# A change to a kernel

A Trainium2 kernel in raw Bass. Each change is traced through the code before it is run; then its result is given, and at the end why.

## The inputs

From the reference program:

~~~python
kernel_name = 'mk_xattn_ffn_d2_seqx_r8_8129e5'
~~~

The reference program's inputs, by name, type and shape:

~~~text
x: float32 [4, 256, 128]
ctx_1024: float32 [4, 512, 128]
mask_1x1xSxS2_ik0: int32 [1, 1, 256, 512]
L0_xattn_Wv: float32 [128, 128]
L0_xattn_Wk: float32 [128, 128]
L0_xattn_Wq: float32 [128, 128]
L0_xattn_Wo: float32 [128, 128]
L0_xattn_bo: float32 [128]
L0_ffn_attn_mask: bool [512, 512]
L0_ffn_Wg: float32 [128, 16]
L0_ffn_Wq: float32 [16, 128, 64]
L0_ffn_bq: float32 [16, 64]
L0_ffn_Wkv: float32 [16, 128, 128]
L0_ffn_bkv: float32 [16, 128]
L0_ffn_Wo: float32 [16, 64, 128]
L0_ffn_bo: float32 [128]
L0_ffn_ln_g: float32 [128]
L0_ffn_ln_b: float32 [128]
L1_xattn_w_q: float32 [128, 128]
L1_xattn_b_q: float32 [128]
L1_xattn_w_k: float32 [128, 128]
L1_xattn_b_k: float32 [128]
L1_xattn_w_v: float32 [128, 128]
L1_xattn_b_v: float32 [128]
L1_xattn_w_o: float32 [128, 128]
L1_xattn_b_o: float32 [128]
L1_ffn_w1: float32 [512, 128]
L1_ffn_conv_w: float32 [512, 1, 3]
L1_ffn_conv_b: float32 [512]
L1_ffn_w2: float32 [128, 512]
~~~

## The kernel

This version passes the check below. Parts that the changes do not touch are left out, as marked.

~~~python
import concourse.bass as bass
from concourse import mybir
from contextlib import ExitStack
B, S, D = 4, 256, 128
SK = 512
H, DH = 16, 8
HID = 512
QT, KT, CH = S // 128, SK // 128, HID // 128
HG = 4
NJ = H // HG
# ... lines 11 to 17 stand in the diff
AT_BLOCK = {lb: k for k, lb in enumerate(BLOCKS)}
UNITS = NB * NJ
STEPS = UNITS * KT
LEAD = 2
PER_BLOCK = NJ * KT
NP = 4
def schedule():
    at = {}
    def add(step, *task):
        at.setdefault(step, []).append(task)
    for k, (layer, b) in enumerate(BLOCKS):
        s = PER_BLOCK * k - 24
        old = AT_BLOCK.get((layer, b - 2))
# ... lines 31 to 92 stand in the diff
    add(3, "mask", 0, 0)
    add(5, "weight_mean", 0, 0)
    add(6, "quant_w", 0, 0)
    return at
TASKS = schedule()
FIRST, LAST = min(TASKS), max(max(TASKS), STEPS)
ORDER = [task for step in range(FIRST, LAST + 1) for task in TASKS.get(step, [])]
JOBS = ("proj_k", "x_t", "proj_q", "proj_v", "out_t", "heads_t", "proj_o", "xq_t", "spread_scale", "up",
        "hid_t", "hq_t", "down", "max_t", "weight_mean")
JOB = {task: n for n, task in enumerate(t for t in ORDER if t[0] in JOBS)}
NTH = {}
for _task in ORDER:
    NTH[_task] = sum(1 for t in NTH if t[0] == _task[0])
def build(nc, x, ctxT, projT, rows, cols, mask, maskT, w1T, conv, w2T, out):
# ... lines 107 to 110 left out
    BO0, GAMMA, BETA, BO1, BV1 = range(5)
# ... lines 112 to 114 left out
    with es:
        def sb(name, shape, dt=f32):
            return es.enter_context(nc.sbuf_tensor(name, shape, dt))
        def sem(name):
            return es.enter_context(nc.semaphore(name))
        res = sb("res", [128, B, QT, D])
        ctx_sb = sb("ctx_sb", [128, B, SK])
        proj = sb("proj", [128, 8, D])
        rows_sb = sb("rows_sb", [128, 5, D])
        cols_sb = sb("cols_sb", [128, 2])
        mask_i = sb("mask_i", [128, QT, SK], i32)
        maskT_i = sb("maskT_i", [128, KT, S], i32)
        w1_sb = sb("w1_sb", [128, HID])
        w2_sb = sb("w2_sb", [128, CH, D])
        conv_sb = sb("conv_sb", [128, CH, 4])
# ... lines 130 to 135 stand in the diff
        kst = [[kst_all[l][64 * i:64 * i + 64, :, :] for i in range(2)] for l in range(2)]
        qst = [[qst_all[l][64 * i:64 * i + 64, :, :] for i in range(2)] for l in range(2)]
        vst = [[sb(f"vst{l}{i}", [128, KT, H, 32]) for i in range(2)] for l in range(2)]
        mask_max = sb("mask_max", [128, QT, SK])
        mask_exp = sb("mask_exp", [128, KT, 2, S], bf16)
        masked = sb("masked", [128, 2, SK], bf16)
        k_f = sb("k_f", [128, SK])
        k_rest = sb("k_rest", [128, SK])
        k_parts = sb("k_parts", [128, 3, SK], bf16)
        q_f = sb("q_f", [128, S])
        q_rest = sb("q_rest", [128, S])
        q_parts = sb("q_parts", [128, 3, S], bf16)
# ... lines 148 to 150 left out
        max_rows = [sb(f"max_rows{i}", [2 * HG, S], bf16) for i in range(2)]
        probs = [sb(f"probs{i}", [128, HG, S]) for i in range(NP)]
        o_raw = sb("o_raw", [128, NJ, S])
        inv_den = sb("inv_den", [128, NJ, HG])
        o_heads = sb("o_heads", [128, QT, H, DH])
        o_t = sb("o_t", [128, S])
        bn = sb("bn", [128, QT, 6])
        moments = sb("moments", [128, QT, 2])
        var_eps = sb("var_eps", [128, QT])
        rstd = sb("rstd", [128, QT])
        xq = [sb(f"xq{l}", [128, QT, D]) for l in range(2)]
        z = sb("z", [128, QT, D])
        xf = sb("xf", [128, QT, D])
        x_t = sb("x_t", [128, S])
        w_sum = sb("w_sum", [128, 2])
        w_mean = sb("w_mean", [128, 2])
# ... lines 167 to 171 left out
        a_inv = sb("a_inv", [128, QT])
        a_scale = sb("a_scale", [128, QT])
        a_back = sb("a_back", [128, QT])
        a_tmp = sb("a_tmp", [128, QT, D])
        a_q = sb("a_q", [128, QT, D], bf16)
        back_diag = sb("back_diag", [128, QT, 128])
        a_t = sb("a_t", [128, S], bf16)
# ... lines 179 to 185 stand in the diff
        h_back = sb("h_back", [128, QT])
        h_tmp = sb("h_tmp", [128, QT, HID])
        h_q = sb("h_q", [128, QT, HID], bf16)
        h_t = sb("h_t", [128, QT, CH, 128], bf16)
        y_out = sb("y_out", [128, QT, D])
        st = [es.enter_context(nc.psum_tensor(f"st{i}", [128, HG, S], f32)) for i in range(2)]
        sm = [es.enter_context(nc.psum_tensor(f"sm{i}", [128, SK], f32)) for i in range(2)]
        pv = es.enter_context(nc.psum_tensor("pv", [128, 512], f32))
        side = es.enter_context(nc.psum_tensor("side", [128, 512], f32))
        side16 = side[:, :].bitcast(bf16)
        x_in = [sem(f"x_in{i}") for i in range(2)]
        ctx_in = [sem(f"ctx_in{i}") for i in range(2)]
        proj_in = sem("proj_in")
        small_in = sem("small_in")
        mask_in = sem("mask_in")
        ffn_in = sem("ffn_in")
        k_written, q_written = sem("k_written"), sem("q_written")
# ... lines 203 to 220 stand in the diff
            layer, b = BLOCKS[k]
            if t == 0 and layer == 0:
                eng.wait_ge(x_in[min(b, 1)], 16)
# ... lines 224 to 230 stand in the diff
        block = es.enter_context(nc.Block())
        @block.sync
        def _(sp):
            sp.dma_start(proj[:, :, :], projT).then_inc(proj_in, 16)
            sp.dma_start(ctx_sb[:, 0:1, :], ctxT[0:1].rearrange("b d k -> d b k")).then_inc(ctx_in[0], 16)
# ... lines 236 to 241 stand in the diff
                    if kind == "write_k":
                        sp.wait_ge(k_split, NTH[("split_k", k, 0)] + 1)
                        sp.dma_start(k_scratch[k].rearrange("p r c -> r p c"), k_parts[:, :, :]).then_inc(k_written, 16)
                    elif kind == "write_q":
                        sp.wait_ge(q_split, NTH[("split_q", k, 0)] + 1)
                        for part, (lo, n) in enumerate(((0, 3), (3, 2), (5, 1))):
                            sp.dma_start(q_scratch[k, lo:lo + n].rearrange("p r c -> r p c"),
                                         q_parts[:, part:part + 1, :].broadcast_to([128, n, S])).then_inc(q_written, 16)
                    elif kind == "read_k":
                        layer, b = BLOCKS[k]
# ... lines 252 to 260 stand in the diff
                                         k_scratch[k, 0:n].rearrange("p (d h) c -> (p d) h c", d=DH)).then_inc(kq_read[k], 16)
                    elif kind == "read_q":
                        layer, b = BLOCKS[k]
                        old = AT_BLOCK.get((layer, b - 2))
                        if old is not None:
                            sp.wait_ge(st_filled, PER_BLOCK * (old + 1))
                        sp.wait_ge(q_written, 48 * (NTH[("write_q", k, 0)] + 1))
                        sp.dma_start(qst[layer][b % 2][0:6 * DH, :, :],
                                     q_scratch[k].rearrange("p (d h) c -> (p d) h c", d=DH)).then_inc(kq_read[k], 16)
                    elif kind == "max_t":
                        layer, b = BLOCKS[k // NJ]
                        j = k % NJ
                        sp.wait_ge(emptied, JOB[task] + 1)
# ... lines 274 to 276 left out
                    elif kind == "store":
                        _, b = BLOCKS[k]
                        sp.wait_ge(emptied, JOB[("down", k, 0)] + 1)
                        sp.dma_start(out[b].rearrange("(t p) d -> p t d", p=128), y_out[:, :, :]).then_inc(stored, 16)
            sp.wait_ge(stored, 16 * B)
        @block.gpsimd
        def _(pool):
            chain = [0]
            def link(ins):
# ... lines 286 to 291 stand in the diff
            pool.wait_ge(g_step, 1)
            chain[0] = 1
            link(nc.gpsimd.affine_select(out=id32[:, :], in_=id32[:, :], compare_op=ALU.not_equal, fill=1.0,
                                         base=0, pattern=[[-1, 128]], channel_multiplier=1))
# ... lines 296 to 307 stand in the diff
            for step in range(FIRST, LAST + 1):
                for task in TASKS.get(step, []):
# ... lines 310 to 322 stand in the diff
                        if k >= 2:
                            pool.wait_ge(filled, JOB[("max_t", k - 2, 0)] + 1)
                        link(nc.gpsimd.tensor_scalar(neg_max[:, :, :], row_max[k % 2][:, :, :], -1.0, None, ALU.mult))
# ... lines 326 to 355 stand in the diff
                            pool.wait_ge(small_in, 32)
                        pool.wait_ge(norm_done, NTH[("norm", k, 0)] + 1)
                        bo = rows_sb[:, (BO0, BO1)[layer]:(BO0, BO1)[layer] + 1, :].broadcast_to([128, QT, D])
                        nc.gpsimd.tensor_tensor(res[:, b, :, :], res[:, b, :, :], bo, ALU.add).then_inc(bo_added, 1)
                    elif kind == "mask":
                        pool.wait_ge(mask_in, 32)
                        nc.gpsimd.tensor_scalar(mask_max[:, :, :], mask_i[:, :, :], 0.0, MASK_MAX, ALU.is_equal, ALU.mult).then_inc(mask_set, 1)
                        for i in range(2):
                            nc.gpsimd.tensor_scalar(mask_exp[:, :, i, :], maskT_i[:, :, :], 0.0, MASK_EXP, ALU.is_equal, ALU.mult).then_inc(mask_set, 1)
                    elif kind == "quant_w":
                        pool.wait_ge(w_mean_set, 1)
                        for i, (w, q) in enumerate(((w1_sb[:, :], w1_q[:, :]),
                                                    (w2_sb[:, :, :].rearrange("p c n -> p (c n)"),
                                                     w2_q[:, :, :].rearrange("p c n -> p (c n)")))):
                            link(nc.gpsimd.tensor_scalar(w_tmp[:, :], w, w_inv[:, i:i + 1], ROUND, ALU.mult, ALU.add))
                            link(nc.gpsimd.tensor_scalar(w_tmp[:, :], w_tmp[:, :], ROUND, 1.0, ALU.subtract, ALU.min))
                            ins = nc.gpsimd.tensor_scalar(q, w_tmp[:, :], -1.0, None, ALU.max)
# ... lines 373 to 400 stand in the diff
            act.dma_start(res[:, 1:B, :, :].rearrange("p b t d -> p (b t) d"),
                          x[1:B].rearrange("b (t p) d -> p (b t) d", p=128)).then_inc(x_in[1], 16)
            act.dma_start(mask_i[:, :, :], mask.rearrange("(t p) k -> p t k", p=128)).then_inc(mask_in, 16)
# ... lines 404 to 406 left out
            act.dma_start(conv_sb[:, :, :], conv.rearrange("(c p) n -> p c n", p=128)).then_inc(ffn_in, 16)
            for step in range(FIRST, LAST + 1):
                if 0 <= step < STEPS:
                    layer, _b = BLOCKS[step // PER_BLOCK]
                    act.wait_ge(st_filled, step + 1)
                    if step >= NP:
# ... lines 413 to 419 stand in the diff
                        act.wait_ge(filled, JOB[("out_t", u // NJ - 1, 1)] + 1)
                    nc.scalar.activation(o_raw[:, u % NJ, :], pv[:, 0:S], ACT.Copy).then_inc(pv_emptied, 1)
                for task in TASKS.get(step, []):
                    kind, k, t = task
                    if kind in ("proj_k", "x_t", "proj_q", "proj_v", "heads_t", "xq_t", "spread_scale", "hq_t", "max_t"):
                        act.wait_ge(filled, JOB[task] + 1)
                    if kind == "proj_k":
# ... lines 427 to 451 stand in the diff
                        nc.scalar.activation(x_t[:, :], side[:, 0:S], ACT.Copy).then_inc(emptied, 1)
                    elif kind == "heads_t":
                        nc.scalar.activation(o_t[:, :], side[:, 0:S], ACT.Copy).then_inc(emptied, 1)
                    elif kind == "xq_t":
                        nc.scalar.activation(a_t[:, :], side16[:, 0:S], ACT.Copy).then_inc(emptied, 1)
                    elif kind == "spread_scale":
                        nc.scalar.activation(back_rows[:, :], side[:, 0:S], ACT.Copy).then_inc(emptied, 1)
                    elif kind == "hq_t":
                        nc.scalar.activation(h_t[:, t, :, :].rearrange("p c n -> p (c n)"), side16[:, 0:HID], ACT.Copy).then_inc(emptied, 1)
                    elif kind == "max_t":
                        if k >= 2:
                            act.wait_ge(max_placed[k % 2], 32 * (k // 2))
                        nc.scalar.activation(max_rows[k % 2][:, :], side16[0:2 * HG, 0:S], ACT.Copy).then_inc(emptied, 1)
                    elif kind == "conv":
                        act.wait_ge(emptied, JOB[("up", k, 1)] + 1)
                        if NTH[task]:
                            act.wait_ge(filled, JOB[[q for q in JOB if q[0] == "hid_t"][2 * NTH[task] - 1]] + 1)
                        for c in range(CH):
                            nc.scalar.activation(y[:, c, :], hid[:, c, 1:S + 1], ACT.Identity, bias=conv_sb[:, c, 3:4],
# ... lines 471 to 479 stand in the diff
                            act.wait_ge(h_quant, NTH[task] - QT + 1)
                        nc.scalar.activation(h_tmp[:, t, :], side[:, :], ACT.Copy, bias=ROUND,
                                             scale=h_scale[:, t:t + 1]).then_inc(emptied, 1)
        @block.vector
        def _(dve):
            chain = [0]
            def link(ins):
# ... lines 487 to 499 stand in the diff
                    layer, _b = BLOCKS[u // NJ]
                    for n in (2 * (step % KT), 2 * (step % KT) + 1):
                        count = 8 * u + n
                        if u >= 2 and n == 0:
                            dve.wait_ge(max_split, u - 1)
                        if layer == 1 and u // NJ == AT_BLOCK[(1, 0)] and n == 0:
# ... lines 506 to 508 left out
                        if layer == 0:
                            nc.vector.tensor_reduce(m_out, sm[count % 2][:, :], X, ALU.max).then_inc(max_taken, 1)
                        else:
# ... lines 512 to 517 stand in the diff
                        layer, b = BLOCKS[k]
                        src = z if (layer == 0 and t == 2) else res[:, b, :, :]
                        if layer == 0 and t == 2:
                            dve.wait_ge(norm_done, NTH[("norm", k, 1)] + 1)
                        else:
                            res_writers(dve, k, t)
                        if NTH[task]:
                            dve.wait_ge(norm_done, NTH[task])
                        for i in range(QT):
                            ins = nc.vector.bn_stats(bn[:, i, :], src[:, i, :])
                        link(ins)
# ... lines 529 to 534 stand in the diff
                            dve.wait_ge(filled, JOB[[q for q in JOB if q[0] == "heads_t"][NTH[task] // QT - 1]] + 1)
                        o_nat = side[:, :].rearrange("p (j g c) -> p j g c", j=NJ, g=HG)
                        link(nc.vector.reciprocal(inv_den[:, :, :], o_nat[:, :, :, DH]))
                        nc.vector.tensor_tensor(o_heads[:, t, :, :],
                                                side[:, :].rearrange("p (h c) -> p h c", h=H)[:, :, 0:DH],
                                                inv_den[:, :, :].rearrange("p j g -> p (j g)").unsqueeze(2).broadcast_to([128, H, DH]),
                                                ALU.mult).then_inc(emptied, 1)
                    elif kind == "proj_o":
                        layer, b = BLOCKS[k]
                        dve.wait_ge(filled, JOB[task] + 1)
                        dve.wait_ge(bo_added, NTH[("add_bo", k, 0)] + 1)
                        flat = res[:, b, :, :].rearrange("p t d -> p (t d)")
                        nc.vector.tensor_tensor(flat, side[:, 0:S], flat, ALU.add).then_inc(emptied, 1)
                    elif kind == "weight_mean":
                        dve.wait_ge(ffn_in, 48)
                        nc.vector.tensor_reduce(w_sum[:, 0:1], w1_sb[:, :], X, ALU.add, apply_absolute_value=True).then_inc(w_summed, 1)
                        nc.vector.tensor_reduce(w_sum[:, 1:2], w2_sb[:, :, :].rearrange("p c n -> p (c n)"), X, ALU.add,
                                                apply_absolute_value=True).then_inc(w_summed, 1)
                        dve.wait_ge(filled, JOB[task] + 1)
# ... lines 554 to 568 stand in the diff
                            dve.wait_ge(emptied, JOB[("spread_scale", k, 0)] + 1)
                            if NTH[task] == 0:
                                dve.wait_ge(hid_set, 1)
                            else:
                                dve.wait_ge(tapped, CH * (NTH[task] // 2))
                        nc.vector.tensor_tensor(hid[:, 2 * t:2 * t + 2, 1:S + 1],
                                                side[:, :].rearrange("p (c s) -> p c s", c=2),
                                                back_rows[:, :].unsqueeze(1).broadcast_to([128, 2, S]), ALU.mult).then_inc(emptied, 1)
                    elif kind == "conv":
                        for c in range(CH):
                            dve.wait_ge(tapped, CH * NTH[task] + c + 1)
                            link(nc.vector.scalar_tensor_tensor(y[:, c, :], hid[:, c, 0:S], conv_sb[:, c, 0:1], y[:, c, :],
                                                                ALU.mult, ALU.add))
                            ins = nc.vector.scalar_tensor_tensor(y[:, c, :], hid[:, c, 2:S + 2], conv_sb[:, c, 2:3], y[:, c, :],
# ... lines 583 to 599 stand in the diff
                        if NTH[task]:
                            dve.wait_ge(stored, 16 * NTH[task])
                        for i in range(QT):
                            ins = nc.vector.scalar_tensor_tensor(y_out[:, i, :], side[:, 128 * i:128 * i + 128], h_back[:, i:i + 1],
                                                                 res[:, b, i, :], ALU.mult, ALU.add)
                        ins.then_inc(emptied, 1)
        @block.tensor
        def _(pe):
            def scores_t(step):
# ... lines 609 to 614 stand in the diff
                    pe.wait_ge(exp_done, step - 1)
                for g in range(HG):
                    if layer == 1 and g % 2 == 0:
                        if step == PER_BLOCK * AT_BLOCK[(1, 0)] and g == 0:
# ... lines 619 to 624 left out
            def scores(u, n):
# ... lines 626 to 633 left out
                nc.tensor.matmul(sm[count % 2][:, :], qst[layer][b % 2][0:6 * DH, h, 128 * t:128 * t + 128],
                                 kst[layer][b % 2][0:6 * DH, h, :], start=True, stop=True).then_inc(sm_filled, 1)
            def weighted(step):
                k, j, kt = step // PER_BLOCK, step // KT % NJ, step % KT
                layer, b = BLOCKS[k]
                if step % PER_BLOCK == 0:
                    pe.wait_ge(emptied, JOB[("proj_v", k, 0)] + 1)
                if kt == 0 and step:
                    pe.wait_ge(pv_emptied, step // KT)
                pe.wait_ge(exp_done, step + 1)
                for g in range(HG):
                    ins = nc.tensor.matmul(pv[32 * g:32 * g + 32, 0:S], vst[layer][b % 2][:, kt, HG * j + g, :],
                                           probs[step % NP][:, g, :], start=kt == 0, stop=kt == KT - 1)
                ins.then_inc(pv_done, 1)
            def job(task):
                kind, k, t = task
                if JOB[task]:
                    pe.wait_ge(emptied, JOB[task])
# ... lines 652 to 706 left out
                elif kind == "spread_scale":
                    pe.wait_ge(x_quant, 2 * NTH[task] + 2)
                    ins = nc.tensor.matmul(side[:, 0:S], ones[:, :], back_diag[:, :, :].rearrange("p t s -> p (t s)"),
                                           start=True, stop=True)
                elif kind == "up":
                    if t == 0:
                        pe.wait_ge(emptied, JOB[("xq_t", k, 0)] + 1)
# ... lines 714 to 719 left out
                elif kind == "hid_t":
                    pe.wait_ge(silued, NTH[("silu", k, 0)] + 1)
                    for c in range(CH):
                        ins = nc.tensor.transpose(side[:, 128 * c:128 * c + 128], y[:, c, 128 * t:128 * t + 128], id32[:, :])
                elif kind == "hq_t":
                    pe.wait_ge(h_quant, NTH[("quant_h", k, t)] + 1)
                    for c in range(CH):
                        ins = nc.tensor.transpose(side16[:, 128 * c:128 * c + 128], h_q[:, t, 128 * c:128 * c + 128], id16[:, :])
                elif kind == "down":
                    pe.wait_ge(emptied, JOB[("hq_t", k, 1)] + 1)
# ... lines 730 to 733 left out
                ins.then_inc(filled, 1)
            for step in range(FIRST, LAST + 1):
                if 0 <= step + 1 < STEPS:
                    scores_t(step + 1)
                u = step // KT + LEAD
                if 0 <= u < UNITS:
                    for n in (2 * (step % KT), 2 * (step % KT) + 1):
                        scores(u, n)
# ... lines 742 to 749 stand in the diff
    from concourse.bass_utils import run_bass_kernel_spmd
    a = {name: np.asarray(value) for name, value in inputs.items()}
    by_dim = np.arange(D).reshape(H, DH).T.reshape(-1)
# ... lines 753 to 774 left out
~~~

## The check

Each version is built for the chip and then run in the instruction-level simulator with its race detector on. The run must end, and the outputs must be finite and agree with the reference within bounds. A version can fail by a data race, a semaphore race, a deadlock, NaN or inf, wrong values, a read of memory that it has not written, or a refusal by the build. The simulator fills memory that was never written with NaN and refuses most reads of bytes that still belong to an earlier tile.

## Change 1, to the kernel above

~~~diff
--- before.py
+++ after.py
@@ -11,7 +11,6 @@
 EPS = 1e-5
 SCALES = (D ** -0.5, DH ** -0.5)
 ROUND = 12582912.0
-ONE_PAIR = 1.0019379854202271
 MASK_MAX, MASK_EXP = -1e30, -3e38
 BLOCKS = [(0, 0), (0, 1), (0, 2), (1, 0), (0, 3), (1, 1), (1, 2), (1, 3)]
 NB = len(BLOCKS)
@@ -31,62 +30,55 @@
         free = PER_BLOCK * (old + 1) if old is not None else -99
         if layer == 0:
             add(s, "stats", k, 0)
-            add(s, "norm", k, 0)
-            add(s + 1, "proj_k", k, 0)
-            add(s + 1, "split_k", k, 0)
-            add(s + 1, "write_k", k, 0)
+            add(s + 1, "norm", k, 0)
             add(s + 2, "x_t", k, 0)
             add(s + 3, "proj_q", k, 0)
             add(s + 3, "split_q", k, 0)
             add(s + 4, "write_q", k, 0)
             add(s + 4, "add_bo", k, 0)
-            add(max(s + 5, free), "read_k", k, 0)
             add(max(s + 7, free), "read_q", k, 0)
-            add(max(s + 5, free + 1), "proj_v", k, 0)
-        else:
-            add(s + 1, "proj_k", k, 0)
-            add(s + 1, "split_k", k, 0)
-            add(s + 2, "write_k", k, 0)
-            add(max(s + 5, free), "read_k", k, 0)
-            add(max(s + 5, free + 1), "proj_v", k, 0)
+        add(s + 1, "proj_k", k, 0)
+        add(s + 1, "split_k", k, 0)
+        add(s + 3, "write_k", k, 0)
+        add(max(s + 6, free), "read_k", k, 0)
+        add(max(s + 5, free + 1), "proj_v", k, 0)
         e = PER_BLOCK * (k + 1)
-        add(e + 1, "out_t", k, 0)
-        add(e + 2, "out_t", k, 1)
-        add(e + 3, "heads_t", k, 0)
-        add(e + 4, "proj_o", k, 0)
-        add(e + 5, "stats", k, 1)
-        add(e + 5, "norm", k, 1)
+        add(e + 2, "out_t", k, 0)
+        add(e + 3, "out_t", k, 1)
+        add(e + 4, "heads_t", k, 0)
+        add(e + 5, "proj_o", k, 0)
+        add(e + 6, "stats", k, 1)
+        add(e + 7, "norm", k, 1)
         if layer == 0:
             k1 = AT_BLOCK[(1, b)]
             old = AT_BLOCK.get((1, b - 2))
             free = PER_BLOCK * (old + 1) if old is not None else -99
-            add(e + 6, "stats", k, 2)
-            add(e + 6, "norm", k, 2)
-            add(e + 8, "stats", k1, 0)
-            add(e + 8, "norm", k1, 0)
-            add(e + 9, "x_t", k1, 0)
-            add(e + 10, "proj_q", k1, 0)
-            add(e + 10, "split_q", k1, 0)
-            add(e + 10, "add_bo", k1, 0)
-            add(e + 11, "write_q", k1, 0)
-            add(max(e + 13, free), "read_q", k1, 0)
+            add(e + 8, "stats", k, 2)
+            add(e + 9, "norm", k, 2)
+            add(e + 11, "stats", k1, 0)
+            add(e + 12, "norm", k1, 0)
+            add(e + 13, "x_t", k1, 0)
+            add(e + 14, "proj_q", k1, 0)
+            add(e + 14, "split_q", k1, 0)
+            add(e + 14, "add_bo", k1, 0)
+            add(e + 15, "write_q", k1, 0)
+            add(max(e + 17, free), "read_q", k1, 0)
         else:
-            add(e + 6, "row_scale", k, 0)
-            add(e + 7, "quant_x", k, 0)
-            add(e + 8, "xq_t", k, 0)
-            add(e + 9, "spread_scale", k, 0)
-            add(e + 10, "up", k, 0)
-            add(e + 11, "up", k, 1)
-            add(e + 12, "conv", k, 0)
-            add(e + 14, "silu", k, 0)
+            add(e + 8, "quant_x", k, 0)
+            add(e + 9, "xq_t", k, 0)
+            add(e + 10, "spread_scale", k, 0)
+            add(e + 11, "up", k, 0)
+            add(e + 12, "up", k, 1)
+            add(e + 13, "conv", k, 0)
+            add(e + 15, "silu", k, 0)
             add(e + 17, "hid_t", k, 0)
-            add(e + 17, "quant_h", k, 0)
             add(e + 18, "hid_t", k, 1)
-            add(e + 18, "quant_h", k, 1)
-            add(e + 19, "hq_t", k, 0)
-            add(e + 20, "hq_t", k, 1)
-            add(e + 21, "down", k, 0)
-            add(e + 22, "store", k, 0)
+            add(e + 18, "quant_h", k, 0)
+            add(e + 19, "quant_h", k, 1)
+            add(e + 20, "hq_t", k, 0)
+            add(e + 21, "hq_t", k, 1)
+            add(e + 22, "down", k, 0)
+            add(e + 23, "store", k, 0)
     for u in range(UNITS):
         add(KT * (u - 1), "split_max", u, 0)
         add(KT * (u - 1) + 1, "max_t", u, 0)
@@ -130,6 +122,7 @@
         id32 = sb("id32", [128, 128])
         id16 = sb("id16", [128, 128], bf16)
         ones = sb("ones", [128, 128])
+        ones16 = sb("ones16", [128, 128], bf16)
         neghalf = sb("neghalf", [128, QT])
         kst_all = [sb(f"kst{l}", [128, H, SK], bf16) for l in range(2)]
         qst_all = [sb(f"qst{l}", [128, H, S], bf16) for l in range(2)]
@@ -179,7 +172,7 @@
         back_rows = sb("back_rows", [128, S])
         hid = sb("hid", [128, CH, S + 2])
         y = sb("y", [128, CH, S])
-        e_neg = sb("e_neg", [128, CH, S])
+        tanh_y = sb("tanh_y", [128, CH, S])
         h_max = sb("h_max", [128, QT])
         h_inv = sb("h_inv", [128, QT])
         h_scale = sb("h_scale", [128, QT])
@@ -203,18 +196,20 @@
         kq_read = [sem(f"kq_read{k}") for k in range(NB)]
         max_placed = [sem(f"max_placed{i}") for i in range(2)]
         stored = sem("stored")
-        id_set, ones_set, v_set, k_set, k1_set, hid_set = (
-            sem(n) for n in ("id_set", "ones_set", "v_set", "k_set", "k1_set", "hid_set"))
+        id_set, ones_set, ones16_set, v_set, hid_set = (
+            sem(n) for n in ("id_set", "ones_set", "ones16_set", "v_set", "hid_set"))
+        k_ones = sem("k_ones")
         sm_filled, max_taken = sem("sm_filled"), sem("max_taken")
         st_filled, exp_done, pv_done, pv_emptied = (sem(n) for n in ("st_filled", "exp_done", "pv_done", "pv_emptied"))
         max_split = sem("max_split")
         filled, emptied = sem("filled"), sem("emptied")
         k_split, q_split = sem("k_split"), sem("q_split")
-        stats_done, norm_done, bo_added = sem("stats_done"), sem("norm_done"), sem("bo_added")
+        stats_done, rstd_done, norm_done = sem("stats_done"), sem("rstd_done"), sem("norm_done")
+        ffn0_added, bo_added = sem("ffn0_added"), sem("bo_added")
         mask_set = sem("mask_set")
         w_summed, w_mean_set, w_quant = sem("w_summed"), sem("w_mean_set"), sem("w_quant")
-        scaled, x_quant = sem("scaled"), sem("x_quant")
-        tapped, conved, expned, plus1, recip, silued = (sem(n) for n in ("tapped", "conved", "expned", "plus1", "recip", "silued"))
+        x_quant = sem("x_quant")
+        tapped, conved, tanhed, silued = (sem(n) for n in ("tapped", "conved", "tanhed", "silued"))
         h_scaled, h_quant = sem("h_scaled"), sem("h_quant")
         v_step, g_step = sem("v_step"), sem("g_step")
         def res_writers(eng, k, t):
@@ -224,7 +219,7 @@
             elif t == 1:
                 eng.wait_ge(emptied, JOB[("proj_o", k, 0)] + 1)
             else:
-                eng.wait_ge(norm_done, NTH[("norm", AT_BLOCK[(0, b)], 2)] + 1)
+                eng.wait_ge(ffn0_added, b + 1)
         def norm_target(k, t):
             layer, _ = BLOCKS[k]
             return xq[layer] if t == 0 else (z if layer == 0 else xf)
@@ -236,6 +231,10 @@
             sp.dma_start(cols_sb[:, :], cols).then_inc(small_in, 16)
             sp.dma_start(rows_sb[:, :, :], rows.partition_broadcast(128)).then_inc(small_in, 16)
             sp.dma_start(ctx_sb[:, 1:B, :], ctxT[1:B].rearrange("b d k -> d b k")).then_inc(ctx_in[1], 16)
+            sp.wait_ge(ones16_set, 1)
+            for layer in range(2):
+                for i in range(2):
+                    sp.dma_start(kst[layer][i][6 * DH:6 * DH + 2, :, :], ones16[:, :]).then_inc(k_ones, 16)
             for step in range(FIRST, LAST + 1):
                 for task in TASKS.get(step, []):
                     kind, k, t = task
@@ -252,9 +251,6 @@
                         old = AT_BLOCK.get((layer, b - 2))
                         if old is not None:
                             sp.wait_ge(st_filled, PER_BLOCK * (old + 1))
-                        if NTH[task] == 0:
-                            sp.wait_ge(k_set, 2)
-                            sp.wait_ge(k1_set, 2)
                         sp.wait_ge(k_written, 16 * (NTH[("write_k", k, 0)] + 1))
                         for lo, n in ((0, 3), (3, 2), (5, 1)):
                             sp.dma_start(kst[layer][b % 2][DH * lo:DH * (lo + n), :, :],
@@ -286,6 +282,7 @@
                 chain[0] += 1
                 ins.then_inc(g_step, 1)
                 pool.wait_ge(g_step, chain[0])
+            nc.gpsimd.memset(ones16[:, :], 1.0).then_inc(ones16_set, 1)
             nc.gpsimd.memset(id32[:, :], 0.0).then_inc(g_step, 1)
             nc.gpsimd.memset(ones[:, :], 1.0).then_inc(ones_set, 1)
             nc.gpsimd.memset(neghalf[:, :], -0.5).then_inc(ones_set, 1)
@@ -296,12 +293,7 @@
             nc.gpsimd.tensor_copy(id16[:, :], id32[:, :]).then_inc(id_set, 1)
             pool.wait_ge(id_set, 1)
             pool.wait_ge(ones_set, 2)
-            for i in range(2):
-                nc.gpsimd.memset(kst_all[1][64 * i + 32:64 * i + 64, :, :].rearrange("p h c -> p (h c)").bitcast(f32),
-                                 ONE_PAIR).then_inc(k1_set, 1)
-                pool.wait_ge(k1_set, i + 1)
             def split(src, rest, parts, done):
-                link(nc.gpsimd.tensor_copy(parts[:, 0, :], src[:, :]))
                 link(nc.gpsimd.tensor_tensor(rest[:, :], src[:, :], parts[:, 0, :], ALU.subtract))
                 link(nc.gpsimd.tensor_copy(parts[:, 1, :], rest[:, :]))
                 nc.gpsimd.tensor_tensor(parts[:, 2, :], rest[:, :], parts[:, 1, :], ALU.subtract).then_inc(done, 1)
@@ -310,13 +302,9 @@
                     kind, k, t = task
                     if kind == "split_k":
                         pool.wait_ge(emptied, JOB[("proj_k", k, 0)] + 1)
-                        if NTH[task]:
-                            pool.wait_ge(k_written, 16 * NTH[task])
                         split(k_f, k_rest, k_parts, k_split)
                     elif kind == "split_q":
                         pool.wait_ge(emptied, JOB[("proj_q", k, 0)] + 1)
-                        if NTH[task]:
-                            pool.wait_ge(q_written, 48 * NTH[task])
                         split(q_f, q_rest, q_parts, q_split)
                     elif kind == "split_max":
                         pool.wait_ge(max_taken, 8 * (k + 1))
@@ -326,30 +314,18 @@
                         link(nc.gpsimd.tensor_copy(max_parts[k % 2][:, :, 0, :], neg_max[:, :, :]))
                         nc.gpsimd.tensor_tensor(max_parts[k % 2][:, :, 1, :], neg_max[:, :, :],
                                                 max_parts[k % 2][:, :, 0, :], ALU.subtract).then_inc(max_split, 1)
-                    elif kind == "norm":
-                        layer, b = BLOCKS[k]
-                        dst = norm_target(k, t)
-                        src = z if (layer == 0 and t == 2) else res[:, b, :, :]
-                        pool.wait_ge(stats_done, NTH[("stats", k, t)] + 1)
-                        if t == 0:
-                            before = [q for q in JOB if q[0] == "x_t" and BLOCKS[q[1]][0] == layer and NTH[q] < NTH[("x_t", k, 0)]]
-                            if before:
-                                pool.wait_ge(filled, JOB[before[-1]] + 1)
+                    elif kind == "stats":
+                        pool.wait_ge(stats_done, NTH[task] + 1)
                         link(nc.gpsimd.tensor_scalar(var_eps[:, :], moments[:, :, 1], EPS, None, ALU.add))
-                        link(nc.gpsimd.tensor_tensor(rstd[:, :], var_eps[:, :], neghalf[:, :], ALU.pow))
-                        for i in range(QT):
-                            rows_in = src[:, i, :]
-                            ins = nc.gpsimd.tensor_scalar(dst[:, i, :], rows_in, moments[:, i, 0:1], rstd[:, i:i + 1],
-                                                          ALU.subtract, ALU.mult)
-                        if layer == 0 and t == 2:
-                            link(ins)
-                            bc = [QT, D]
-                            gamma = rows_sb[:, GAMMA:GAMMA + 1, :].broadcast_to([128, *bc])
-                            beta = rows_sb[:, BETA:BETA + 1, :].broadcast_to([128, *bc])
-                            link(nc.gpsimd.tensor_tensor(z[:, :, :], z[:, :, :], gamma, ALU.mult))
-                            link(nc.gpsimd.tensor_tensor(z[:, :, :], z[:, :, :], beta, ALU.add))
-                            ins = nc.gpsimd.tensor_tensor(res[:, b, :, :], res[:, b, :, :], z[:, :, :], ALU.add)
-                        ins.then_inc(norm_done, 1)
+                        nc.gpsimd.tensor_tensor(rstd[:, :], var_eps[:, :], neghalf[:, :], ALU.pow).then_inc(rstd_done, 1)
+                    elif kind == "norm" and t == 2:
+                        layer, b = BLOCKS[k]
+                        pool.wait_ge(norm_done, NTH[task] + 1)
+                        gamma = rows_sb[:, GAMMA:GAMMA + 1, :].broadcast_to([128, QT, D])
+                        beta = rows_sb[:, BETA:BETA + 1, :].broadcast_to([128, QT, D])
+                        link(nc.gpsimd.tensor_tensor(z[:, :, :], z[:, :, :], gamma, ALU.mult))
+                        link(nc.gpsimd.tensor_tensor(z[:, :, :], z[:, :, :], beta, ALU.add))
+                        nc.gpsimd.tensor_tensor(res[:, b, :, :], res[:, b, :, :], z[:, :, :], ALU.add).then_inc(ffn0_added, 1)
                     elif kind == "add_bo":
                         layer, b = BLOCKS[k]
                         if NTH[task] == 0:
@@ -373,28 +349,6 @@
                             if i == 0:
                                 link(ins)
                         ins.then_inc(w_quant, 1)
-                    elif kind == "quant_x":
-                        pool.wait_ge(scaled, NTH[task] + 1)
-                        if NTH[task]:
-                            pool.wait_ge(filled, JOB[[q for q in JOB if q[0] == "spread_scale"][NTH[task] - 1]] + 1)
-                        for i in range(QT):
-                            ins = nc.gpsimd.tensor_scalar(a_tmp[:, i, :], xf[:, i, :], a_scale[:, i:i + 1], ROUND, ALU.mult, ALU.add)
-                        link(ins)
-                        nc.gpsimd.tensor_scalar(a_q[:, :, :], a_tmp[:, :, :], ROUND, None, ALU.subtract).then_inc(x_quant, 1)
-                        for i in range(QT):
-                            ins = nc.gpsimd.tensor_scalar(back_diag[:, i, :], id32[:, :], a_back[:, i:i + 1], None, ALU.mult)
-                        ins.then_inc(x_quant, 1)
-                    elif kind == "silu":
-                        flat = [a[:, :, :] for a in (e_neg, y)]
-                        pool.wait_ge(expned, NTH[task] + 1)
-                        nc.gpsimd.tensor_scalar(flat[0], flat[0], 1.0, None, ALU.add).then_inc(plus1, 1)
-                        pool.wait_ge(recip, NTH[task] + 1)
-                        nc.gpsimd.tensor_tensor(flat[1], flat[1], flat[0], ALU.mult).then_inc(silued, 1)
-                    elif kind == "quant_h":
-                        pool.wait_ge(emptied, JOB[("hid_t", k, t)] + 1)
-                        if NTH[task] >= QT:
-                            pool.wait_ge(filled, JOB[[q for q in JOB if q[0] == "hq_t"][NTH[task] - QT]] + 1)
-                        nc.gpsimd.tensor_scalar(h_q[:, t, :], h_tmp[:, t, :], ROUND, None, ALU.subtract).then_inc(h_quant, 1)
         @block.scalar
         def _(act):
             act.dma_start(res[:, 0, :, :], x[0].rearrange("(t p) d -> p t d", p=128)).then_inc(x_in[0], 16)
@@ -413,7 +367,7 @@
                         act.wait_ge(pv_done, step - NP + 1)
                     nc.scalar.activation(probs[step % NP][:, :, :], st[step % 2][:, :, :], ACT.Exp,
                                          scale=SCALES[layer]).then_inc(exp_done, 1)
-                if step >= KT and step % KT == 0 and step // KT <= UNITS:
+                if step > KT and step % KT == 1 and step // KT <= UNITS:
                     u = step // KT - 1
                     act.wait_ge(pv_done, KT * (u + 1))
                     if u >= NJ and u % NJ == 0:
@@ -427,25 +381,31 @@
                         layer, b = BLOCKS[k]
                         if NTH[task]:
                             act.wait_ge(k_split, NTH[task])
-                        if layer == 0:
-                            nc.scalar.activation(k_f[:, :], side[:, :], ACT.Copy).then_inc(emptied, 1)
-                        else:
-                            nc.scalar.activation(k_f[:, :], side[:, :], ACT.Identity, bias=cols_sb[:, 1:2]).then_inc(emptied, 1)
+                            act.wait_ge(k_written, 16 * NTH[task])
+                        for dst in (k_parts[:, 0, :], k_f[:, :]):
+                            if layer == 0:
+                                ins = nc.scalar.activation(dst, side[:, :], ACT.Copy)
+                            else:
+                                ins = nc.scalar.activation(dst, side[:, :], ACT.Identity, bias=cols_sb[:, 1:2])
+                        ins.then_inc(emptied, 1)
                     elif kind == "proj_q":
                         layer, b = BLOCKS[k]
                         if NTH[task]:
                             act.wait_ge(q_split, NTH[task])
-                        if layer == 0:
-                            nc.scalar.activation(q_f[:, :], side[:, 0:S], ACT.Copy).then_inc(emptied, 1)
-                        else:
-                            nc.scalar.activation(q_f[:, :], side[:, 0:S], ACT.Identity, bias=cols_sb[:, 0:1]).then_inc(emptied, 1)
+                            act.wait_ge(q_written, 48 * NTH[task])
+                        for dst in (q_parts[:, 0, :], q_f[:, :]):
+                            if layer == 0:
+                                ins = nc.scalar.activation(dst, side[:, 0:S], ACT.Copy)
+                            else:
+                                ins = nc.scalar.activation(dst, side[:, 0:S], ACT.Identity, bias=cols_sb[:, 0:1])
+                        ins.then_inc(emptied, 1)
                     elif kind == "proj_v":
                         layer, b = BLOCKS[k]
                         old = AT_BLOCK.get((layer, b - 2))
                         if old is not None:
                             act.wait_ge(pv_done, PER_BLOCK * (old + 1))
-                        if NTH[task] == 0:
-                            act.wait_ge(v_set, 8)
+                        if old is None:
+                            act.wait_ge(v_set, 1 + 2 * layer + b % 2)
                         nc.scalar.activation(vst[layer][b % 2][:, :, :, 0:DH],
                                              side[:, :].rearrange("p (t h d) -> p t h d", t=KT, h=H), ACT.Copy).then_inc(emptied, 1)
                     elif kind == "x_t":
@@ -471,9 +431,7 @@
                                                  scale=conv_sb[:, c, 1:2]).then_inc(tapped, 1)
                     elif kind == "silu":
                         act.wait_ge(conved, NTH[task] + 1)
-                        if NTH[task]:
-                            act.wait_ge(silued, NTH[task])
-                        nc.scalar.activation(e_neg[:, :, :], y[:, :, :], ACT.Exp, scale=-1.0).then_inc(expned, 1)
+                        nc.scalar.activation(tanh_y[:, :, :], y[:, :, :], ACT.Tanh, scale=0.5).then_inc(tanhed, 1)
                     elif kind == "hid_t":
                         act.wait_ge(h_scaled, NTH[task] + 1)
                         if NTH[task] >= QT:
@@ -487,13 +445,10 @@
                 chain[0] += 1
                 ins.then_inc(v_step, 1)
                 dve.wait_ge(v_step, chain[0])
-            for i in range(2):
-                nc.vector.memset(kst_all[0][64 * i + 32:64 * i + 64, :, :].rearrange("p h c -> p (h c)").bitcast(f32), ONE_PAIR).then_inc(k_set, 1)
-            for l, i in ((0, 0), (0, 1), (1, 0), (1, 1)):
-                nc.vector.memset(vst[l][i][:, :, :, :].rearrange("p t h d -> p (t h d)"), 0.0).then_inc(v_set, 1)
-                dve.wait_ge(v_set, 4 * l + 2 * i + 1)
-                nc.vector.memset(vst[l][i][:, :, :, DH:DH + 1], 1.0).then_inc(v_set, 1)
-            nc.vector.memset(hid[:, :, :], 0.0).then_inc(hid_set, 1)
+            def clear_v(layer, i):
+                link(nc.vector.memset(vst[layer][i][:, :, :, :].rearrange("p t h d -> p (t h d)"), 0.0))
+                nc.vector.memset(vst[layer][i][:, :, :, DH:DH + 1], 1.0).then_inc(v_set, 1)
+            clear_v(0, 0)
             for step in range(FIRST, LAST + 1):
                 u = step // KT + LEAD
                 if 0 <= u < UNITS:
@@ -512,6 +467,12 @@
                             dve.wait_ge(max_taken, count - 1)
                             nc.vector.tensor_tensor_reduce(masked[:, n % 2, :], sm[count % 2][:, :], mask_max[:, n // HG, :],
                                                            1.0, MASK_EXP, ALU.add, ALU.max, m_out).then_inc(max_taken, 1)
+                if step == -16:
+                    clear_v(0, 1)
+                elif step == -4:
+                    clear_v(1, 0)
+                    clear_v(1, 1)
+                    nc.vector.memset(hid[:, :, :], 0.0).then_inc(hid_set, 1)
                 for task in TASKS.get(step, []):
                     kind, k, t = task
                     if kind == "stats":
@@ -529,6 +490,21 @@
                         for i in range(QT):
                             ins = nc.vector.bn_aggr(moments[:, i, :], bn[:, i, :])
                         ins.then_inc(stats_done, 1)
+                    elif kind == "norm":
+                        layer, b = BLOCKS[k]
+                        dst = norm_target(k, t)
+                        src = z if (layer == 0 and t == 2) else res[:, b, :, :]
+                        dve.wait_ge(rstd_done, NTH[task] + 1)
+                        if t == 0:
+                            before = [q for q in JOB if q[0] == "x_t" and BLOCKS[q[1]][0] == layer and NTH[q] < NTH[("x_t", k, 0)]]
+                            if before:
+                                dve.wait_ge(filled, JOB[before[-1]] + 1)
+                        if layer == 0 and t == 1 and b:
+                            dve.wait_ge(ffn0_added, b)
+                        for i in range(QT):
+                            ins = nc.vector.tensor_scalar(dst[:, i, :], src[:, i, :], moments[:, i, 0:1], rstd[:, i:i + 1],
+                                                          ALU.subtract, ALU.mult)
+                        ins.then_inc(norm_done, 1)
                     elif kind == "out_t":
                         dve.wait_ge(filled, JOB[task] + 1)
                         if NTH[task] >= QT and t == 0:
@@ -554,15 +530,22 @@
                         nc.vector.tensor_scalar(w_mean[:, :], side[:, 0:2], 1.0 / (D * HID), EPS, ALU.mult, ALU.max).then_inc(emptied, 1)
                         dve.wait_ge(emptied, JOB[task] + 1)
                         nc.vector.reciprocal(w_inv[:, :], w_mean[:, :]).then_inc(w_mean_set, 1)
-                    elif kind == "row_scale":
+                    elif kind == "quant_x":
                         dve.wait_ge(norm_done, NTH[("norm", k, 1)] + 1)
                         if NTH[task]:
-                            dve.wait_ge(x_quant, 2 * NTH[task])
+                            dve.wait_ge(filled, JOB[[q for q in JOB if q[0] == "spread_scale"][NTH[task] - 1]] + 1)
                         link(nc.vector.tensor_reduce(amax[:, :], xf[:, :, :], X, ALU.max, apply_absolute_value=True))
                         link(nc.vector.tensor_scalar(amax[:, :], amax[:, :], EPS, None, ALU.max))
                         link(nc.vector.reciprocal(a_inv[:, :], amax[:, :]))
                         nc.vector.tensor_scalar(a_back[:, :], amax[:, :], w_mean[:, 0:1], 1.0 / 127.0, ALU.mult, ALU.mult)
-                        nc.vector.tensor_scalar(a_scale[:, :], a_inv[:, :], 127.0, None, ALU.mult).then_inc(scaled, 1)
+                        link(nc.vector.tensor_scalar(a_scale[:, :], a_inv[:, :], 127.0, None, ALU.mult))
+                        for i in range(QT):
+                            ins = nc.vector.tensor_scalar(a_tmp[:, i, :], xf[:, i, :], a_scale[:, i:i + 1], ROUND, ALU.mult, ALU.add)
+                        link(ins)
+                        nc.vector.tensor_scalar(a_q[:, :, :], a_tmp[:, :, :], ROUND, None, ALU.subtract).then_inc(x_quant, 1)
+                        for i in range(QT):
+                            ins = nc.vector.tensor_scalar(back_diag[:, i, :], id32[:, :], a_back[:, i:i + 1], None, ALU.mult)
+                        ins.then_inc(x_quant, 1)
                     elif kind == "up":
                         dve.wait_ge(filled, JOB[task] + 1)
                         if t == 0:
@@ -583,17 +566,22 @@
                                                                  ALU.mult, ALU.add)
                         ins.then_inc(conved, 1)
                     elif kind == "silu":
-                        dve.wait_ge(plus1, NTH[task] + 1)
-                        flat = e_neg[:, :, :].rearrange("p c s -> p (c s)")
-                        nc.vector.reciprocal(flat, flat).then_inc(recip, 1)
+                        dve.wait_ge(tanhed, NTH[task] + 1)
+                        flat = [a[:, :, :].rearrange("p c s -> p (c s)") for a in (tanh_y, y)]
+                        nc.vector.scalar_tensor_tensor(flat[1], flat[0], 1.0, flat[1], ALU.add, ALU.mult).then_inc(silued, 1)
                     elif kind == "hid_t":
                         dve.wait_ge(filled, JOB[task] + 1)
                         m, inv = h_max[:, t:t + 1], h_inv[:, t:t + 1]
                         link(nc.vector.tensor_reduce(m, side[:, :], X, ALU.max, apply_absolute_value=True))
-                        link(nc.vector.tensor_scalar(m, m, EPS, None, ALU.max))
+                        link(nc.vector.tensor_scalar(m, m, 2 * EPS, None, ALU.max))
                         link(nc.vector.reciprocal(inv, m))
-                        nc.vector.tensor_scalar(h_back[:, t:t + 1], m, w_mean[:, 1:2], 1.0 / 127.0, ALU.mult, ALU.mult)
+                        nc.vector.tensor_scalar(h_back[:, t:t + 1], m, w_mean[:, 1:2], 0.5 / 127.0, ALU.mult, ALU.mult)
                         nc.vector.tensor_scalar(h_scale[:, t:t + 1], inv, 127.0, None, ALU.mult).then_inc(h_scaled, 1)
+                    elif kind == "quant_h":
+                        dve.wait_ge(emptied, JOB[("hid_t", k, t)] + 1)
+                        if NTH[task] >= QT:
+                            dve.wait_ge(filled, JOB[[q for q in JOB if q[0] == "hq_t"][NTH[task] - QT]] + 1)
+                        nc.vector.tensor_scalar(h_q[:, t, :], h_tmp[:, t, :], ROUND, None, ALU.subtract).then_inc(h_quant, 1)
                     elif kind == "down":
                         _, b = BLOCKS[k]
                         dve.wait_ge(filled, JOB[task] + 1)
@@ -609,6 +597,8 @@
                 k, j, kt = step // PER_BLOCK, step // KT % NJ, step % KT
                 layer, b = BLOCKS[k]
                 ks, qs, u = kst[layer][b % 2], qst[layer][b % 2], step // KT
+                if step == 0:
+                    pe.wait_ge(k_ones, 64)
                 if kt == 0:
                     pe.wait_ge(max_placed[u % 2], 32 * (u // 2 + 1))
                 if step >= 2:
@@ -742,8 +732,9 @@
                 for task in TASKS.get(step, []):
                     if task in JOB:
                         job(task)
-                if 0 <= step < STEPS:
-                    weighted(step)
+                if 2 <= step <= STEPS and step % 2 == 0:
+                    weighted(step - 2)
+                    weighted(step - 1)
 def kernel(**inputs):
     import numpy as np
     import concourse.bacc as bacc
~~~

### Trace

1. The hunks in order.
- Constants: `ONE_PAIR` is deleted.
- `schedule`: new step offsets; `row_scale` is gone; `norm` now comes one step after its `stats`; `write_k` is at s+3.
- Buffers: `ones16` [128,128] bf16 is added and `e_neg` is renamed `tanh_y`.
- Semaphores: `ones16_set`, `k_ones`, `rstd_done`, `ffn0_added` and `tanhed` are added. `k_set`, `k1_set`, `scaled`, `expned`, `plus1` and `recip` are removed.
- `res_writers`: it waits on `ffn0_added`.
- SP: four DMAs write ones into kst partitions 48 and 49 of each half; the `k_set` waits are gone.
- Pool: `ones16` memset, shorter `split`, `stats` makes rstd, `norm` keeps only t == 2, and `quant_x`, `silu` and `quant_h` are gone.
- ACT: pv copy at step % 4 == 1; proj_k and proj_q write part 0 and the f32 copy; `v_set` thresholds change; Tanh replaces Exp.
- DVE: `clear_v` is spread out; `norm`, `quant_x`, `silu` and `quant_h` run here.
- PE: wait `k_ones` 64 at step 0; `weighted` in pairs on even steps.

2. Ones rows. `kst[layer][i][6 * DH:6 * DH + 2, :, :]` covers 2·16·512 = 16384 elements, and `ones16` holds 128·128 = 16384. The shapes differ but the counts agree; the printed lines do not show whether the builder wants equal shapes. SP waits `ones16_set` 1, which the pool memset increments. Four DMAs of 16 give 64, and `pe.wait_ge(k_ones, 64)` asks for that full sum before the first `scores_t`. read_k writes rows 0 to 47 only, and `scores` reads rows 0 to 47, so dropping `k_set` leaves no overlap unordered. The rows read in `scores_t` are in lines left out.

3. proj_k and split. ACT writes `k_parts[:, 0, :]`, then `k_f`, and increments `emptied` on the second. The Trainium skill calls the ScalarE queue strict FIFO, so the second instruction's completion covers the first. Is the old DMA read of k_parts finished? For task n, `act.wait_ge(k_written, 16 * NTH[task])` demands every earlier write_k. With n = 1 that is 16, from write_k 0 at step -21, and proj_k 1 sits at -7. No later DMA can pad the count, since write n follows proj n. proj_q is alike with 48: layer 0 lands at 11 mod 16 and its write at 12, layer 1 at 14 and 15.

4. Pairs of weighted. PE at step 2 runs 0 and 1, at step 4 runs 2 and 3. ACT at step 5 waits `pv_done` 4, then copies pv and raises `pv_emptied` to 1; PE at step 6 runs weighted(4), which waits for 1. ACT exp at step 5 needs `pv_done` 2, available from PE step 2, and `st_filled` 6, from PE step 4. At the end, PE step 128 runs 126 and 127, and ACT at 129 copies u = 31. out_t is at e+2, after the copy at e+1. No cycle here.

5. v memsets. `clear_v(0, 0)` gives `v_set` 1; step -16 gives 2; step -4 gives 3 and 4. The thresholds `1 + 2 * layer + b % 2` are 1, 2, 3 and 4. proj_v for k = 1 is at -3. The orders match.

6. `norm` on DVE. The chain is bn_aggr raises `stats_done`, pool makes rstd and raises `rstd_done`, and DVE norm waits `rstd_done, NTH[task] + 1`. In addition the unchanged line in the DVE `stats` branch reads `if NTH[task]: dve.wait_ge(norm_done, NTH[task])`. It protects moments and rstd, which have one buffer each. Before the change norm ran on the pool; now `norm_done` is raised by DVE itself. So stats n+1 may stand in the DVE queue only after norm n. Does the schedule always give that?

7. List the stats steps. BLOCKS has layer 0 at k = 0, 1, 2, 4.
- (0,0): s = -24. (1,0): -8. (2,0): 8.
- (0,1): e = 16, so 22. (0,2): 24.
- (3,0), as k1 of block 0: 16 + 11 = 27.
- (1,1): e = 32, so 38. (1,2): 32 + 8 = 40.
- (4,0): s = 64 - 24 = 40.

Two stats fall on step 40. The k loop appends (1,2) first and (4,0) second, so their NTH values are 7 and 8.

8. List the norms: -23, -7, 9, 23, 25, 28 and 39, seven in all through step 40. norm (1,2) is at e+9 = 41, and norm (4,0) at s+1 = 41 too. On DVE in step 40, stats (1,2) waits `norm_done` 7, which holds after norm (1,1) at 39. Then stats (4,0) waits `norm_done` 8. The eighth increment comes only from `ins.then_inc(norm_done, 1)` of norm (1,2), queued on DVE at step 41 behind this wait.

9. Could another engine supply it? The pool's norm branch now increments `ffn0_added`, not `norm_done`, and it waits `norm_done, NTH[task] + 1` itself. No other line raises `norm_done`. Does something between steps 40 and 41 reorder the tasks? `for task in TASKS.get(step, [])` emits them in order, and raw engine streams run in program order. The wait can never be met, so DVE stops; max_taken and emptied stop with it and the others starve. The old schedule had stats (1,2) at 38, and its norms were on the pool, so that wait had a live source. Elsewhere stats and norm alternate: offsets 6/7, 8/9 and 11/12, and the only other candidates, k = 3 and 5, are layer 1 with no stats at s.

10. Remaining places. z: DVE norm t = 1 waits `ffn0_added, b` before overwriting what the pool reads. quant_x: `a_q` is rewritten after the previous spread_scale `filled`, which follows xq_t. silu: (tanh(y/2)+1)·y is twice silu, matched by `0.5 / 127.0` and `2 * EPS`; tanh for item N waits `conved` N+1, behind silu N on DVE. rstd: the pool overwrites it only after `stats_done`, itself behind the previous norm. No race is seen before step 40.

11. Weighing. The self-wait on DVE at step 40 holds on every schedule and follows from printed lines alone. The unequal shapes in the ones DMA are the only other doubt, and they would be a build matter. The forecast is a deadlock: stats (4,0) waiting for `norm_done` 8 ahead of the norm that would raise it.

Verdict before the run: it deadlocks (chance of passing: 3 in 100).

### Result

The version deadlocked.

~~~text
DeadlockException: Deadlock detected!
simulate(): machine quiescent with 27 timeline(s) still parked — deadlock:
  core 0 I-146: parked on SemWait { wait: SyncWait { sync_type: semaphore, id: 135, ant_name: Some("emptied"), wait_mode: sem_ge_imm, wait_value: Some(38), wait_reg: None }, receive_overhead_ns: 0 }
  core 0 I-1847: parked on SemWait { wait: SyncWait { sync_type: semaphore, id: 140, ant_name: Some("norm_done"), wait_mode: sem_ge_imm, wait_value: Some(8), wait_reg: None }, receive_overhead_ns: 7 }
  core 0 I-3582: parked on SemWait { wait: SyncWait { sync_type: semaphore, id: 133, ant_name: Some("max_split"), wait_mode: sem_ge_imm, wait_value: Some(12), wait_reg: None }, receive_overhead_ns: 29 }
[cut]
~~~

## Trying a fix

Steps 6 to 9 of the trace found this fault. I-1847's `norm_done` 8 is DVE's self-wait in `stats` (4,0). I-3582's `max_split` 12 is owed by pool's `split_max` 11, queued behind that `stats`; I-146's `emptied` 38 is SP's `max_t` 11. The printed message is cut. Each `stats` needs its predecessor's `norm` queued first.

~~~diff
--- before.py
+++ after.py
@@ -30,6 +30,6 @@
         free = PER_BLOCK * (old + 1) if old is not None else -99
         if layer == 0:
-            add(s, "stats", k, 0)
-            add(s + 1, "norm", k, 0)
+            add(s + 1, "stats", k, 0)
+            add(s + 2, "norm", k, 0)
             add(s + 2, "x_t", k, 0)
             add(s + 3, "proj_q", k, 0)
~~~

Step 41 now holds norm (1,2) and then stats (4,0), since the loop adds k = 1 first; norm (4,0) is at 42 and the next stats at 43. All other pairs still alternate, and job numbers do not change. Norm and `x_t` now share a step, but norm needs nothing from that `x_t`. The main risk is a fault in the ones rows, the quantization or the left-out lines that the deadlock hid. Chance of passing: 82 in 100.

The patched version passed the check.

The run confirms that separating the two stats tasks ends the deadlock, and that nothing it hid fails in the simulator; the patched version was not run on a chip. The patch cures the fault: norm (1,2) is now queued before stats (4,0). It gives up the step between `norm` and `x_t` in each layer 0 block's first norm. Every other hunk stays. The printed schedule shows no second collision to mend.

## Why change 1 failed

The deciding rule comes from the code: an engine cannot wait on an increment placed later in its own stream. The Trainium skill's PSUM page calls the VectorE queue strict FIFO, so a chip would hang too (not run). Before the change two stats also met at step 40 (`e + 8` for k1 = 5, and k = 4), but the pool raised `norm_done`, so DVE's wait had a live source.

The trace in hindsight. The forecast was right, and steps 6 to 9 decided it. Two side claims are false. One is in step 10: "tanh for item N waits `conved` N+1, behind silu N on DVE". Conv N stands behind silu N-1; silu N itself waits for that tanh. The conclusion about `tanh_y` still holds. The other is in step 9, which calls k = 3 and 5 "the only other candidates". k = 7 is one too, since its s is 88 and `stats` (4,2) is at 80 + 8 = 88. It is also layer 1 with no `stats` at s, so the conclusion stands. Step 2 left open whether the builder takes the unequal DMA shapes; the version was built and simulated, and the patched version passed with them, so it does. What `scores_t` reads in kst stayed on left-out lines.

To carry over. When the producer of a semaphore moves onto the engine that waits for it, list both kinds of task in issue order and check that each wait's value can be reached without an increment placed later in that stream. Two waiting tasks in one schedule step are a good first place to look.
